# A change to a kernel

A Trainium2 kernel in raw Bass. Each change is traced through the code before it is run; then its result is given, and at the end why.

## The inputs

From the reference program:

~~~python
kernel_name = 'mk_macaron_d2_jaxref_r4_87f14c'
~~~

The reference program's inputs, by name, type and shape:

~~~text
L0_attn_x: float32 [4, 1024, 256]
L0_attn_W_qkv: float32 [768, 256]
L0_attn_W_o: float32 [256, 256]
L0_ffn_W_router: float32 [256, 4]
L0_ffn_W1: float32 [4, 256, 1024]
L0_ffn_b1: float32 [4, 1024]
L0_ffn_Wo: float32 [1024, 256]
L0_ffn_bo: float32 [256]
L0_ffn_ln_gamma: float32 [256]
L0_ffn_ln_beta: float32 [256]
L1_attn_Wqkv: float32 [256, 768]
L1_attn_bqkv: float32 [768]
L1_attn_gamma_q: float32 [256]
L1_attn_beta_q: float32 [256]
L1_attn_gamma_k: float32 [256]
L1_attn_beta_k: float32 [256]
L1_attn_Wo: float32 [256, 256]
L1_attn_bo: float32 [256]
L1_ffn_w_gate: float32 [704, 256]
L1_ffn_w_up: float32 [704, 256]
L1_ffn_w_down: float32 [256, 704]
~~~

## The kernel

This version passes the check below. Parts that the changes do not touch are left out, as marked.

~~~python
from contextlib import ExitStack
import concourse.bass as bass
from concourse import mybir
F32 = mybir.dt.float32
BF16 = mybir.dt.bfloat16
I32 = mybir.dt.int32
U32 = mybir.dt.uint32
ALU = mybir.AluOpType
ACT = mybir.ActivationFunctionType
AX = mybir.AxisListType
P = 128
BATCH, SEQ, D = 4, 1024, 256
TOKENS = BATCH * SEQ
TILES = TOKENS // P
BT = SEQ // P
KD = D // P
HEADS, HD = 16, 16
# ... lines 18 to 25 left out
BLOCK = 16
LN_EPS = 1e-5
# ... lines 28 to 31 left out
def pipeline(eng, n, stages, unroll=2):
    deepest = max(stage[0] for stage in stages)
    head = -(-(deepest + 2) // unroll) * unroll
    tail = n - n % unroll
    def step(s, static, phase):
        for k, stage, *every in stages:
            p = (phase - k) % unroll
            if (not static or 0 <= s - k < n) and (not every or p % every[0] == 0):
                stage(s - k, p)
    for s in range(min(head, n + deepest)):
        step(s, True, s % unroll)
    if tail > head:
        with eng.Fori(head, tail - unroll + 1, unroll) as s:
            for u in range(unroll):
                step(s + u if u else s, False, u)
    for s in range(max(tail, head), n + deepest):
        step(s, True, s % unroll)
def reuse(eng, sem, t, per=1, back=2):
    if not isinstance(t, int) or t >= back:
        eng.wait_ge(sem, (t - back + 1) * per)
class Chain:
    def __init__(self, eng, sem, per, pause=None, tiles=1):
        self.eng, self.sem, self.per, self.pause, self.tiles = eng, sem, per, pause, tiles
    def at(self, t):
        self.base, self.n = t * self.per, 0
        return self
    def done(self, ins):
        self.n += 1
        assert self.n <= self.per * self.tiles
        ins.then_inc(self.sem, 1)
    def link(self, ins):
        self.done(ins)
        self.eng.wait_ge(self.sem, self.base + self.n)
    def end(self):
        assert self.n == self.per * self.tiles, self.n
class Store:
    pass
def take_moments(dve, c, x, stats, moments, eps):
    dve.memset(c.pause, 0.0)
    c.link(dve.bn_stats(stats, x))
# ... lines 72 to 77 stand in the diff
    loaded, made, zeroed = sem("setup_loaded"), sem("setup_made"), sem("setup_zeroed")
    filled = sem("setup_slots_filled")
    with nc.Block() as block:
        LOADS = 12
        @block.sync
        def _(sp):
            x = st.x_in.rearrange("(t p) d -> p t d", p=P)
            for q in range(4):
                sp.dma_start(st.X[:, q * 8:q * 8 + 8, :], x[:, q * 8:q * 8 + 8, :]).then_inc(loaded, 16)
            sp.dma_start(st.w_router[:], st.router_in.rearrange("(k p) e -> p k e", p=P)).then_inc(loaded, 16)
            for row, src in ((st.bo_moe, st.bo_in), (st.gamma, st.gamma_in), (st.beta, st.beta_in)):
                sp.dma_start(row[:], src.partition_broadcast(P)).then_inc(loaded, 16)
            for w, src in ((st.wo_attn, st.wo_attn_in),):
# ... lines 91 to 100 left out
        def _(pool):
            pool.memset(st.ident[:], 0.0).then_inc(made, 1)
# ... lines 103 to 108 left out
            pool.memset(st.minus_half[:], -0.5).then_inc(made, 1)
            pool.memset(st.half[:], 0.5).then_inc(made, 1)
# ... lines 111 to 130 left out
        def _(dve):
            dve.memset(st.zeros[:], 0.0).then_inc(zeroed, 1)
            dve.wait_ge(loaded, 16 * LOADS)
            dve.tensor_scalar(st.gamma[:], st.gamma[:], 0.5, None, ALU.mult).then_inc(zeroed, 1)
            dve.tensor_scalar(st.beta[:], st.beta[:], 0.5, None, ALU.mult).then_inc(zeroed, 1)
def route_phase(nc, st, sem, tag, after_attention):
    normed, turned, evacuated = sem(tag + "normed"), sem(tag + "turned"), sem(tag + "evacuated")
    moment, rooted = sem(tag + "moment"), sem(tag + "rooted")
# ... lines 139 to 142 left out
    MOMENTS = 4 if after_attention else 3
    with ExitStack() as ctx:
        sb = lambda n, s, d=F32: ctx.enter_context(nc.sbuf_tensor(tag + n, s, d))
        ps = lambda n, s, d=F32: ctx.enter_context(nc.psum_tensor(tag + n, s, d))
        xn = [sb(f"xn{i}", [P, D]) for i in (0, 1)]
        stats = [sb(f"stats{i}", [P, 6]) for i in (0, 1)]
        moments = [sb(f"moments{i}", [P, 2]) for i in (0, 1)]
        rstd = [sb(f"rstd{i}", [P, 1]) for i in (0, 1)]
        xnT = [sb(f"xnT{i}", [P, KD, P]) for i in (0, 1)]
# ... lines 152 to 166 left out
        psT = [ps(f"psT{i}", [P, 512]) for i in (0, 1)]
        psL = [ps(f"psL{i}", [P, 512]) for i in (0, 1)]
        psA = [ps(f"psA{i}", [P, 512]) for i in (0, 1)]
# ... lines 170 to 173 left out
        def _(sp):
            if after_attention:
                with sp.Fori(0, BATCH) as b:
                    with sp.Fori(0, BT - 1, 2) as pair:
                        for p in (0, 1):
                            sp.wait_ge(ot_used, b * BT + pair + p + 1)
# ... lines 180 to 182 left out
        def _(dve):
            chain = Chain(dve, moment, MOMENTS, st.pause[:])
            def measure(t, p):
# ... lines 186 to 192 left out
            def norm(t, p):
                dve.wait_ge(rooted, t + 1)
                reuse(dve, turned, t)
                reuse(dve, kept, t)
                normalize(dve, xn[p][:], st.X[:, t, :], moments[p][:], rstd[p][:]).then_inc(normed, 1)
# ... lines 198 to 229 left out
            for e in range(EXPERTS):
                base = rank[:, e, :]
                ins = dve.scalar_tensor_tensor(out=filled[:, e, :], in0=first[:, e:e + 1].broadcast_to([P, TILES]),
# ... lines 233 to 247 left out
        def _(act):
            def evacuate(t, p):
                act.wait_ge(turned, t + 1)
                reuse(act, logit, t)
                act.activation(xnT[p][:].rearrange("p k q -> p (k q)"), psT[p][:, 0:D],
                               ACT.Copy).then_inc(evacuated, 1)
            pipeline(act, TILES, [(0, evacuate)])
        @block.gpsimd
        def _(pool):
            def root(t, p):
                pool.wait_ge(moment, MOMENTS * (t + 1))
                reuse(pool, normed, t)
                pool.tensor_tensor(rstd[p][:], moments[p][:, 1:2], st.minus_half[:], ALU.pow).then_inc(rooted, 1)
# ... lines 261 to 271 left out
        def _(pe):
            def project(t, p):
# ... lines 274 to 281 left out
            def turn(t, p):
# ... lines 283 to 302 left out
def expert_phase(nc, st, sem, tag):
    names = ("turned evacuated up biased gelu gturned gevac down out rooted normed scaled").split()
    turned, evacuated, up, biased, gelu, gturned, gevac, down, out, rooted, normed, scaled = (sem(tag + n) for n in names)
# ... lines 306 to 310 left out
    with ExitStack() as ctx:
        sb = lambda n, s, d=F32: ctx.enter_context(nc.sbuf_tensor(tag + n, s, d))
        ps = lambda n, s, d=F32: ctx.enter_context(nc.psum_tensor(tag + n, s, d))
# ... lines 314 to 322 left out
        stats = [sb(f"stats{i}", [P, 6]) for i in (0, 1)]
        moments = [sb(f"moments{i}", [P, 2]) for i in (0, 1)]
        rstd = [sb(f"rstd{i}", [P, 1]) for i in (0, 1)]
        psT = [ps(f"psT{i}", [P, 512]) for i in (0, 1)]
# ... lines 327 to 346 left out
        def _(pe):
            pe.wait_ge(w_in, 16)
            def turn(t, p):
# ... lines 350 to 378 left out
        def _(act):
            def evacuate(t, p):
# ... lines 381 to 394 left out
        def _(dve):
# ... lines 396 to 411 left out
            def norm(t, p):
# ... lines 413 to 416 left out
        def _(pool):
            chain = Chain(pool, scaled, SCALE)
            def root(t, p):
# ... lines 420 to 437 left out
def qkv_phase(nc, st, sem, tag):
    names = "moment rooted normed turned evacuated qk high rest cut v v_out".split()
    moment, rooted, normed, turned, evacuated, qk, high, rest, cut, v_ready, v_out = (sem(tag + n) for n in names)
    stored = [sem(tag + f"stored{i}") for i in (0, 1)]
    G = 4
    NG = TILES // G
    CH = 2 * D // P
    MOMENTS = 4
    with ExitStack() as ctx:
        sb = lambda n, s, d=F32: ctx.enter_context(nc.sbuf_tensor(tag + n, s, d))
        ps = lambda n, s, d=F32: ctx.enter_context(nc.psum_tensor(tag + n, s, d))
        stats = [sb(f"stats{i}", [P, 6]) for i in (0, 1)]
        moments = [sb(f"moments{i}", [P, G, 2]) for i in (0, 1)]
        rstd = [sb(f"rstd{i}", [P, G]) for i in (0, 1)]
        xn = [sb(f"xn{i}", [P, G, D]) for i in (0, 1)]
        xnT = [sb(f"xnT{i}", [P, KD, G * P]) for i in (0, 1)]
# ... lines 454 to 457 left out
        psT = [ps(f"psT{i}", [P, 512]) for i in (0, 1)]
        psQ = [ps(f"psQ{i}", [P, 512]) for i in (0, 1)]
# ... lines 460 to 462 left out
        def _(dve):
            chain = Chain(dve, moment, MOMENTS * G, st.pause[:])
            def measure(g, p):
# ... lines 466 to 472 left out
            def norm(g, p):
# ... lines 474 to 490 left out
        def _(pool):
            def root(g, p):
# ... lines 493 to 505 left out
        def _(sp):
            def store(g, p):
                for c in range(CH):
                    sp.wait_ge(cut, g * CH + c + 1)
                    side, half = c // KD, c % KD
# ... lines 511 to 518 left out
        def _(pe):
            def turn(g, p):
# ... lines 521 to 528 left out
            def project(g, p):
# ... lines 530 to 546 left out
        def _(act):
            def evacuate(g, p):
# ... lines 549 to 567 left out
def attention_phase(nc, st, sem, tag):
# ... lines 569 to 580 left out
    with ExitStack() as ctx:
        sb = lambda n, s, d=F32: ctx.enter_context(nc.sbuf_tensor(tag + n, s, d))
        ps = lambda n, s, d=F32: ctx.enter_context(nc.psum_tensor(tag + n, s, d))
# ... lines 584 to 596 left out
        psO = ps("psO", [P, SEQ])
# ... lines 598 to 667 left out
        def _(pe):
# ... lines 669 to 703 left out
            def weigh(it, p, kt):
# ... lines 705 to 741 left out
        def _(dve):
# ... lines 743 to 750 left out
            def close_max(it, p):
                c = chain.at(it)
                dve.wait_ge(reduced, it * RING + UNITS)
                half = BT // 2
# ... lines 755 to 759 left out
                flat = neg_max[:].rearrange("p h t -> p (h t)")
# ... lines 761 to 768 left out
            def invert(it, p):
# ... lines 770 to 772 left out
                dve.reciprocal(ri[:], psO[:]).then_inc(inverted, 1)
# ... lines 774 to 789 left out
        def _(act):
            def pair(it, p):
# ... lines 792 to 796 left out
            def exps(it, p, kt):
                for h in range(HG):
                    v = kt * HG + h
                    act.wait_ge(raised, it * BT * HG + v + 1)
                    if h == 0 and (not opening(it) or kt >= 2):
                        act.wait_ge(weighted, it * BT + kt - 1)
                    act.activation(PT[v % (2 * HG)][:, kt * P:], psE[v % 2][:, kt * P:], ACT.Exp,
                                   scale=float(HD) ** -0.5).then_inc(expd, 1)
            def take_out(it, p):
                act.wait_ge(weighted, BT * (it + 1))
                if not opening(it):
                    act.wait_ge(scaled, it)
                act.activation(ou[:], psO[:], ACT.Copy).then_inc(o_out, 1)
# ... lines 810 to 821 left out
    c.link(dve.tensor_reduce(scale, x, AX.X, ALU.max, apply_absolute_value=True))
# ... lines 823 to 827 left out
    c.link(dve.scalar_tensor_tensor(out=v, in0=v, scalar=1.0 - 2.0 ** -24, in1=m, op0=ALU.mult, op1=ALU.add))
    return wide(scale)
def fp4_weights_phase(nc, st, sem):
    loaded, quant, turned, out = (sem("fw_" + n) for n in ("loaded", "quant", "turned", "out"))
    with ExitStack() as ctx:
        sb = lambda n, s, d=F32: ctx.enter_context(nc.sbuf_tensor("fw_" + n, s, d))
# ... lines 834 to 839 left out
        ps = [ctx.enter_context(nc.psum_tensor(f"fw_ps{i}", [P, 512], F32)) for i in (0, 1)]
# ... lines 841 to 846 left out
        def _(sp):
# ... lines 848 to 855 left out
            sp.dma_start(st.lin_w[:], st.lin_qkv_in.rearrange("(k p) f -> p k f", p=P)).then_inc(loaded, 16)
            sp.dma_start(st.lin_wo[:], st.lin_wo_in.rearrange("(k p) f -> p k f", p=P)).then_inc(loaded, 16)
            sp.wait_ge(loaded, 16 * 13)
        @block.vector
        def _(dve):
# ... lines 861 to 866 left out
            for i, w in enumerate(raw):
# ... lines 868 to 870 left out
                vv, mm = (a[:, 0:n].rearrange("p (b e) -> p b e", e=BLOCK) for a in (v, m))
                back = quantize(dve, c, x, vv, mm, scale[:, 0:n // BLOCK], inverse[:, 0:n // BLOCK])
# ... lines 873 to 876 left out
        def _(pe):
            for n, (i, r, k) in enumerate(pieces):
                pe.wait_ge(quant, STEPS * (i + 1))
                if n >= 2:
                    pe.wait_ge(turned, n - 1)
                    pe.wait_ge(out, 1 + n - 1)
                pe.transpose(ps[n % 2][:, 0:P], raw[i][:, r, k * P:(k + 1) * P], st.ident[:]).then_inc(turned, 1)
        @block.scalar
        def _(act):
            for n, (i, r, k) in enumerate(pieces):
                act.wait_ge(turned, n + 1)
# ... lines 888 to 892 left out
                act.activation(dst, ps[n % 2][:, 0:width], ACT.Copy).then_inc(out, 1)
def fp4_ffn_phase(nc, st, sem, tag):
    names = ("moment rooted normq xdone turned evacuated gated silu multiplied hquant hdone hturned hevac down "
             "added padded").split()
    (moment, rooted, normq, xdone, turned, evacuated, gated, silu, multiplied, hquant, hdone, hturned, hevac, down,
     added, padded) = (sem(tag + n) for n in names)
    MOMENTS, NORMQ, XD, SIL, HQ, HD2 = 3, 4, 1, 2, 7, 2
    XB, HB = D // BLOCK, FI // BLOCK
    with ExitStack() as ctx:
        sb = lambda n, s, d=F32: ctx.enter_context(nc.sbuf_tensor(tag + n, s, d))
        ps = lambda n, s, d=F32: ctx.enter_context(nc.psum_tensor(tag + n, s, d))
        stats = [sb(f"stats{i}", [P, 2, 6]) for i in (0, 1)]
        moments = [sb(f"moments{i}", [P, 2, 2]) for i in (0, 1)]
        rstd = [sb(f"rstd{i}", [P, 2]) for i in (0, 1)]
        xn = sb("xn", [P, 2 * D])
# ... lines 908 to 922 left out
        psT = ps("psT", [P, 512])
        psGate = ps("psGate", [P, 1024])
        psUp = ps("psUp", [P, 1024])
        psH = ps("psH", [P, 1024])
        psY = ps("psY", [P, 512])
        blocked = lambda a: a.rearrange("p (b e) -> p b e", e=BLOCK)
        block = ctx.enter_context(nc.Block())
        @block.vector
        def _(dve):
            moment_chain = Chain(dve, moment, MOMENTS, st.pause[:], tiles=2)
            x_chain = Chain(dve, normq, NORMQ, tiles=2)
            h_chain = Chain(dve, hquant, HQ)
            for i in (0, 1):
                dve.memset(hq[i][:, FI:], 0.0).then_inc(padded, 1)
# ... lines 937 to 950 stand in the diff
                dve.wait_ge(rooted, t + 2)
                reuse(dve, xdone, t, XD, back=4)
                normalize(dve, xn[:, 0:D], st.X[:, t, :], moments[i][:, 0, :], rstd[i][:, 0:1])
                c.link(normalize(dve, xn[:, D:], st.X[:, t + 1, :], moments[i][:, 1, :], rstd[i][:, 1:2]))
                quantize(dve, c, blocked(xn[:]), blocked(xv[i][:]), blocked(xm[i][:]), xscale[i][:], xinv[:])
                c.end()
            def quantize_h(t, p):
                c, i = h_chain.at(t), p % 2
                dve.wait_ge(multiplied, t + 1)
                reuse(dve, hdone, t, HD2)
                quantize(dve, c, blocked(h[i][:]), blocked(hv[i][:]), blocked(hm[i][:]), hscale[i][:], hinv[:])
                c.end()
            def add(t, p):
                dve.wait_ge(down, t + 1)
                dve.scalar_tensor_tensor(out=st.X[:, t, :], in0=psY[:, 0:D], scalar=0.5, in1=st.X[:, t, :],
                                         op0=ALU.mult, op1=ALU.add).then_inc(added, 1)
            pipeline(dve, TILES, [(6, quantize_h), (8, add), (0, measure, 2), (2, norm_quantize, 2)], unroll=4)
        @block.gpsimd
        def _(pool):
            x_chain = Chain(pool, xdone, XD, tiles=2)
            h_chain = Chain(pool, hdone, HD2)
            def root(t, p):
                pool.wait_ge(moment, MOMENTS * (t + 2))
                reuse(pool, normq, t, NORMQ, back=4)
                for j in (0, 1):
                    pool.tensor_tensor(rstd[p // 2][:, j:j + 1], moments[p // 2][:, j, 1:2], st.minus_half[:],
                                       ALU.pow).then_inc(rooted, 1)
# ... lines 978 to 985 left out
            def multiply(t, p):
                pool.wait_ge(silu, SIL * (t + 1))
                reuse(pool, hquant, t, HQ)
                pool.tensor_tensor(h[p % 2][:], up[p % 2][:], sil[p % 2][:], ALU.mult).then_inc(multiplied, 1)
# ... lines 990 to 999 left out
        def _(act):
            silu_chain = Chain(act, silu, SIL)
            def evacuate(t, p):
                act.wait_ge(turned, t + 1)
                reuse(act, gated, t)
                act.activation(xqT[p % 2][:].rearrange("p k q -> p (k q)"), psT[:, 0:D], ACT.Copy).then_inc(evacuated, 1)
# ... lines 1006 to 1012 left out
            def evacuate_h(t, p):
                act.wait_ge(hturned, t + 1)
                reuse(act, down, t)
                act.activation(hqT[p % 2][:].rearrange("p k q -> p (k q)"), psH[:, 0:KF * P], ACT.Copy).then_inc(hevac, 1)
            pipeline(act, TILES, [(5, gate), (7, evacuate_h), (4, evacuate)], unroll=4)
        @block.tensor
        def _(pe):
            pe.wait_ge(padded, 2)
            def turn(t, p):
                pe.wait_ge(xdone, XD * (t - p % 2 + 2))
                reuse(pe, evacuated, t, back=1)
                for k in range(KD):
                    mm = pe.transpose(psT[:, k * P:(k + 1) * P], xq[p // 2][:, p % 2, k * P:(k + 1) * P], st.ident[:])
                mm.then_inc(turned, 1)
            def gate_up(t, p):
                pe.wait_ge(evacuated, t + 1)
                reuse(pe, silu, t, SIL, back=1)
# ... lines 1030 to 1033 left out
                mm.then_inc(gated, 1)
            def turn_h(t, p):
                pe.wait_ge(hdone, HD2 * (t + 1))
                reuse(pe, hevac, t, back=1)
                for k in range(KF):
                    mm = pe.transpose(psH[:, k * P:(k + 1) * P], hq[p % 2][:, k * P:(k + 1) * P], st.ident[:])
                mm.then_inc(hturned, 1)
            def down_proj(t, p):
                pe.wait_ge(hevac, t + 1)
                reuse(pe, added, t, back=1)
                for k in range(KF):
                    mm = pe.matmul(psY[:, 0:D], hqT[p % 2][:, k, :], st.w_down[:, k, :], start=k == 0, stop=k == KF - 1)
                mm.then_inc(down, 1)
# ... lines 1047 to 1057 stand in the diff
    with ExitStack() as ctx:
# ... lines 1059 to 1067 stand in the diff
        halfq = two("halfq", [P, KD, 2, P])
        at = two("at", [P, ROWG, 512])
        keep = sb("keep", [P, TILES + 1])
        odd_even = sb("odd_even", [P, 2])
        bdmask = sb("bdmask", [P, KD * CW])
        causal = sb("causal", [P, P])
        state, fresh = sb("state", [P, KD * CW]), sb("fresh", [P, KD * CW])
        denom, y = sb("denom", [P, HEADS]), two("y", [P, D])
        yT = two("yT", [P, KD, P])
        psA = [ps(f"psA{i}", [P, 512]) for i in range(ROWG)]
        psT, psQ, psW, psO = (ps(n, [P, 512]) for n in ("psT", "psQ", "psW", "psO"))
        block = ctx.enter_context(nc.Block())
        def head_at(rg, c, e):
            return c * (HEADS // KD) + 2 * rg + e
        @block.gpsimd
# ... lines 1083 to 1097 stand in the diff
                                   pattern=[[0, HD]], channel_multiplier=1).then_inc(preset, 1)
                n += 1
                pool.wait_ge(preset, n)
                pool.affine_select(out=a, in_=a, compare_op=ALU.is_ge, fill=0.0, base=HD * b + HD - 1,
                                   pattern=[[0, HD]], channel_multiplier=-1).then_inc(preset, 1)
                n += 1
                pool.wait_ge(preset, n)
                for c in range(KD):
                    pool.tensor_copy(bdmask[:, c * CW + b * VW:c * CW + b * VW + HD], a).then_inc(preset, 1)
                    pool.tensor_copy(bdmask[:, c * CW + b * VW + HD:c * CW + (b + 1) * VW], a[:, 0:1]
                                     ).then_inc(preset, 1)
                n += 2 * KD
                pool.wait_ge(preset, n)
                e = odd_even[:, b % 2:b % 2 + 1]
                pool.tensor_tensor(e, e, a[:, 0:1], ALU.add).then_inc(preset, 1)
                n += 1
                pool.wait_ge(preset, n)
            pool.tensor_copy(causal[:], st.upper[:]).then_inc(preset, 1)
            n += 1
            pool.wait_ge(preset, n)
# ... lines 1118 to 1171 stand in the diff
            def bias_qkv(t, p):
# ... lines 1173 to 1193 stand in the diff
                dve.wait_ge(weighted, t + 1)
                reuse(dve, yturned, t)
# ... lines 1196 to 1202 stand in the diff
                dve.wait_ge(update, t + 1)
                state_chain.at(t).link(dve.scalar_tensor_tensor(
                    out=fresh[:], in0=psW[:, 0:KD * CW], scalar=keep[:, bass.ds(t + 1, 1)], in1=bdmask[:],
                    op0=ALU.mult, op1=ALU.mult))
            def advance(t, p):
                c = state_chain.at(t)
                c.n = 1
                dve.wait_ge(weighted, t + 1)
                dve.wait_ge(stated, STATED * t + 1)
                c.link(dve.scalar_tensor_tensor(out=state[:], in0=state[:], scalar=keep[:, bass.ds(t + 1, 1)],
# ... lines 1213 to 1225 stand in the diff
            act.wait_ge(preset, 1000)
# ... lines 1227 to 1251 stand in the diff
            def turn(t, p):
                pe.wait_ge(normed, t + 1)
                reuse(pe, kevac, t, KEVAC, back=3)
# ... lines 1255 to 1261 stand in the diff
                reuse(pe, masked, t, MASKED, back=1)
# ... lines 1263 to 1336 stand in the diff
    st.router_in = ins["router_in"]
    st.w1_in = ins["w1_in"]
    st.b1_in = ins["b1_in"]
    st.wo_moe_in = ins["wo_moe_in"]
    st.bo_in = ins["bo_in"]
    st.gamma_in = ins["gamma_in"]
    st.beta_in = ins["beta_in"]
    st.qkv_in = ins["qkv_in"]
    st.wo_attn_in = ins["wo_attn_in"]
    st.w_gate_in = ins["w_gate_in"]
    st.w_up_in = ins["w_up_in"]
    st.w_down_in = ins["w_down_in"]
    st.lin_qkv_in = ins["lin_qkv_in"]
    st.lin_b_in = ins["lin_b_in"]
    st.lin_gq_in = ins["lin_gq_in"]
    st.lin_bq_in = ins["lin_bq_in"]
    st.lin_gk_in = ins["lin_gk_in"]
    st.lin_bk_in = ins["lin_bk_in"]
    st.lin_wo_in = ins["lin_wo_in"]
    st.lin_bo_in = ins["lin_bo_in"]
    def run(phase, *args):
        own = []
        def sem(name):
            own.append(nc.alloc_semaphore(name))
            return own[-1]
# ... lines 1362 to 1364 left out
    st.sorted_x = nc.dram_tensor("sorted_x", [SLOTS * P, D], F32, kind="Internal").ap()
    st.sorted_y = nc.dram_tensor("sorted_y", [SLOTS * P, D], F32, kind="Internal").ap()
    st.qk_parts = nc.dram_tensor("qk_parts", [3, 2, ITS, HG * HD, SEQ], BF16, kind="Internal").ap()
    st.attn_t = nc.dram_tensor("attn_t", [BATCH, GROUPS, P, SEQ], F32, kind="Internal").ap()
    with ExitStack() as ctx:
        def sb(name, shape, dt=F32):
            return ctx.enter_context(nc.sbuf_tensor(name, shape, dt))
        st.X = sb("X", [P, TILES, D])
        st.ident = sb("ident", [P, P])
        st.ident_bf = sb("ident_bf", [P, P], BF16)
        st.ones = sb("ones", [P, P])
        st.upper = sb("upper", [P, P])
        st.hide_k_after_q = sb("hide_k_after_q", [P, P], BF16)
        st.hide_q_before_k = sb("hide_q_before_k", [P, P], BF16)
        st.pick_sum = sb("pick_sum", [P, P])
        st.zeros = sb("zeros", [P, D])
        st.minus_half = sb("minus_half", [P, 1])
        st.half = sb("half", [P, 1])
        st.pause = sb("pause", [P, 1])
        st.w_router = sb("w_router", [P, KD, EXPERTS])
        st.slot = sb("slot", [P, TILES], U32)
        st.expert_of = sb("expert_of", [P, SLOTS], I32)
        st.iota_i = sb("iota_i", [P, SLOTS], I32)
        st.iota_f = sb("iota_f", [P, SLOTS])
# ... lines 1389 to 1409 left out
        st.w_gate = sb("w_gate", [P, KD, FI])
        st.w_up = sb("w_up", [P, KD, FI])
        st.w_down = sb("w_down", [P, KF, D])
        st.lin_w = sb("lin_w", [P, KD, 3 * D])
        st.lin_wo = sb("lin_wo", [P, KD, D])
        st.lin_bias = sb("lin_bias", [P, 3 * D])
        st.lin_gamma = sb("lin_gamma", [P, 2 * D])
        st.lin_beta = sb("lin_beta", [P, 2 * D])
        st.lin_bo = sb("lin_bo", [P, D])
# ... lines 1419 to 1423 left out
def add_phase(nc, st, sem):
    added = sem("gathered_added")
    with nc.Block() as block:
        @block.vector
        def _(dve):
            dve.tensor_tensor(st.X[:], st.X[:], st.gathered[:], ALU.add).then_inc(added, 1)
            dve.wait_ge(added, 1)
def finish_phase(nc, st, sem, out):
    written = sem("written")
    with nc.Block() as block:
        @block.sync
        def _(sp):
            y = out.rearrange("(t p) d -> p t d", p=P)
            for q in range(4):
                sp.dma_start(y[:, q * 8:q * 8 + 8, :], st.X[:, q * 8:q * 8 + 8, :]).then_inc(written, 16)
            sp.wait_ge(written, 16 * 4)
def kernel(**inputs):
# ... lines 1441 to 1472 left out
    ins = {k: nc.dram_tensor(k, v.shape, _mybir.dt.from_np(v.dtype), kind="ExternalInput").ap()
# ... lines 1474 to 1478 left out
~~~

## The check

Each version is built for the chip and then run in the instruction-level simulator with its race detector on. The run must end, and the outputs must be finite and agree with the reference within bounds. A version can fail by a data race, a semaphore race, a deadlock, NaN or inf, wrong values, a read of memory that it has not written, or a refusal by the build. The simulator fills memory that was never written with NaN and refuses most reads of bytes that still belong to an earlier tile.

## Change 1, to the kernel above

~~~diff
--- before.py
+++ after.py
@@ -72,6 +72,15 @@
     dve.memset(c.pause, 0.0)
     c.link(dve.bn_aggr(moments, stats))
     c.done(dve.tensor_scalar(moments[:, 1:2], moments[:, 1:2], eps, None, ALU.add))
+def take_moments_of_pair(dve, c, X, t, stats, moments, eps):
+    dve.memset(c.pause, 0.0)
+    c.done(dve.bn_stats(stats[:, 0, :], X[:, t, :]))
+    c.link(dve.bn_stats(stats[:, 1, :], X[:, t + 1, :]))
+    dve.memset(c.pause, 0.0)
+    c.done(dve.bn_aggr(moments[:, 0, :], stats[:, 0, :]))
+    c.link(dve.bn_aggr(moments[:, 1, :], stats[:, 1, :]))
+    for j in (0, 1):
+        c.done(dve.tensor_scalar(moments[:, j, 1:2], moments[:, j, 1:2], eps, None, ALU.add))
 def normalize(dve, xn, x, moments, rstd):
     return dve.tensor_scalar(xn, x, moments[:, 0:1], rstd, ALU.subtract, ALU.mult)
 def setup_phase(nc, st, sem):
@@ -937,14 +946,7 @@
             def measure(t, p):
                 c, i = moment_chain.at(t), p // 2
                 reuse(dve, rooted, t, back=4)
-                dve.memset(c.pause, 0.0)
-                c.done(dve.bn_stats(stats[i][:, 0, :], st.X[:, t, :]))
-                c.link(dve.bn_stats(stats[i][:, 1, :], st.X[:, t + 1, :]))
-                dve.memset(c.pause, 0.0)
-                c.done(dve.bn_aggr(moments[i][:, 0, :], stats[i][:, 0, :]))
-                c.link(dve.bn_aggr(moments[i][:, 1, :], stats[i][:, 1, :]))
-                c.done(dve.tensor_scalar(moments[i][:, 0, 1:2], moments[i][:, 0, 1:2], LN_EPS, None, ALU.add))
-                c.done(dve.tensor_scalar(moments[i][:, 1, 1:2], moments[i][:, 1, 1:2], LN_EPS, None, ALU.add))
+                take_moments_of_pair(dve, c, st.X, t, stats[i], moments[i], LN_EPS)
                 c.end()
             def norm_quantize(t, p):
                 c, i = x_chain.at(t), p // 2
@@ -1047,11 +1049,11 @@
             pipeline(pe, TILES, [(5, gate_up), (7, turn_h), (4, turn), (8, down_proj)], unroll=4)
 def linear_attention_phase(nc, st, sem, tag):
     names = ("moment rooted normed turned evacuated qkv biased rooted2 scaled affine squared kturned kevac "
-             "pairs masked weighted update stated divided yturned yevac out added preset").split()
+             "pairs masked weighted update stated divided yturned yevac out added shifted preset").split()
     (moment, rooted, normed, turned, evacuated, qkv, biased, rooted2, scaled, affine, squared, kturned, kevac,
      pairs, masked, weighted, update, stated, divided, yturned, yevac, out, added,
-     preset) = (sem(tag + n) for n in names)
-    MOMENTS, BIAS, SCALED, AFFINE, KEVAC, MASKED, STATED, DIVIDED, ADDED = 3, 7, 4, 2, 3, 4, 2, 3, 2
+     shifted, preset) = (sem(tag + n) for n in names)
+    MOMENTS, BIAS, SCALED, AFFINE, KEVAC, MASKED, STATED, DIVIDED, ADDED = 3, 7, 4, 2, 3, 4, 2, 3, 1
     VW = HD + 1
     CW = HEADS // KD * VW
     ROWG = 4
@@ -1059,9 +1061,9 @@
         sb = lambda n, s, d=F32: ctx.enter_context(nc.sbuf_tensor(tag + n, s, d))
         ps = lambda n, s, d=F32: ctx.enter_context(nc.psum_tensor(tag + n, s, d))
         two = lambda n, s, d=F32: [sb(f"{n}{i}", s, d) for i in (0, 1)]
-        stats, moments, rstd = two("stats", [P, 6]), two("moments", [P, 2]), two("rstd", [P, 1])
-        xn, xnT = two("xn", [P, D]), two("xnT", [P, KD, P])
-        qk, vv = two("qk", [P, 2, D]), two("vv", [P, HEADS, VW])
+        stats, moments, rstd = two("stats", [P, 2, 6]), two("moments", [P, 2, 2]), two("rstd", [P, 2])
+        xn, xnT = two("xn", [P, 2, D]), two("xnT", [P, KD, P])
+        qk, vv = two("qk", [P, 2, D]), [sb(f"vv{i}", [P, HEADS, VW]) for i in range(4)]
         stats2, moments2, rstd2 = two("stats2", [P, 2, 6]), two("moments2", [P, 2, 2]), two("rstd2", [P, 2])
         qn, ker = two("qn", [P, 2, D]), two("ker", [P, 2, D])
         kerT = two("kerT", [P, 2, KD, P])
@@ -1083,15 +1085,15 @@
         def _(pool):
             pool.memset(odd_even[:], 0.0).then_inc(preset, 1)
             pool.memset(bdmask[:], 0.0).then_inc(preset, 1)
-            for i in (0, 1):
+            for i in range(4):
                 pool.memset(vv[i][:], 1.0).then_inc(preset, 1)
             pool.memset(state[:], 0.0).then_inc(preset, 1)
             pool.memset(keep[:], 1.0).then_inc(preset, 1)
-            pool.wait_ge(preset, 6)
+            pool.wait_ge(preset, 8)
             pool.memset(keep[:, 0:TILES + 1:BT], 0.0).then_inc(preset, 1)
             pool.memset(y[0][:, 0:P], 1.0).then_inc(preset, 1)
-            pool.wait_ge(preset, 8)
-            n = 8
+            pool.wait_ge(preset, 10)
+            n = 10
             for b in range(HEADS // KD):
                 a = y[0][:, b * HD:(b + 1) * HD]
                 pool.affine_select(out=a, in_=a, compare_op=ALU.is_ge, fill=0.0, base=-HD * b,
@@ -1118,54 +1120,61 @@
             pool.sem_inc(preset, 1000)
             affine_chain = Chain(pool, affine, AFFINE)
             def root(t, p):
-                pool.wait_ge(moment, MOMENTS * (t + 1))
-                reuse(pool, normed, t)
-                pool.tensor_tensor(rstd[p][:], moments[p][:, 1:2], st.minus_half[:], ALU.pow).then_inc(rooted, 1)
+                pool.wait_ge(moment, MOMENTS * (t + 2))
+                reuse(pool, normed, t, back=4)
+                for j in (0, 1):
+                    pool.tensor_tensor(rstd[p // 2][:, j:j + 1], moments[p // 2][:, j, 1:2], st.minus_half[:],
+                                       ALU.pow).then_inc(rooted, 1)
+            def shift(t, p):
+                pool.wait_ge(normed, t - p % 2 + 2)
+                pool.tensor_tensor(st.X[:, t, :], st.X[:, t, :], st.lin_bo[:], ALU.add).then_inc(shifted, 1)
             def root_qk(t, p):
                 pool.wait_ge(biased, BIAS * (t + 1))
                 reuse(pool, scaled, t, SCALED)
-                pool.tensor_tensor(rstd2[p][:], moments2[p][:, :, 1], st.half[:].broadcast_to([P, 2]),
+                pool.tensor_tensor(rstd2[p % 2][:], moments2[p % 2][:, :, 1], st.half[:].broadcast_to([P, 2]),
                                    ALU.pow).then_inc(rooted2, 1)
             def affine_qk(t, p):
                 c = affine_chain.at(t)
                 pool.wait_ge(scaled, SCALED * (t + 1))
-                flat = qn[p][:].rearrange("p a d -> p (a d)")
+                flat = qn[p % 2][:].rearrange("p a d -> p (a d)")
                 c.link(pool.tensor_tensor(flat, flat, st.lin_gamma[:], ALU.mult))
                 c.done(pool.tensor_tensor(flat, flat, st.lin_beta[:], ALU.add))
                 c.end()
-            pipeline(pool, TILES, [(0, root), (2, root_qk), (3, affine_qk)])
+            pipeline(pool, TILES, [(5, affine_qk), (4, root_qk), (3, shift), (1, root, 2)], unroll=4)
         @block.vector
         def _(dve):
-            moment_chain = Chain(dve, moment, MOMENTS, st.pause[:])
+            moment_chain = Chain(dve, moment, MOMENTS, st.pause[:], tiles=2)
             bias_chain = Chain(dve, biased, BIAS)
             scale_chain, mask_chain = Chain(dve, scaled, SCALED), Chain(dve, masked, MASKED)
             state_chain, divide_chain = Chain(dve, stated, STATED), Chain(dve, divided, DIVIDED)
-            add_chain = Chain(dve, added, ADDED)
             dve.wait_ge(preset, 1000)
             def measure(t, p):
-                c = moment_chain.at(t)
-                reuse(dve, rooted, t)
-                take_moments(dve, c, st.X[:, t, :], stats[p][:], moments[p][:], LN_EPS)
+                c, i = moment_chain.at(t), p // 2
+                reuse(dve, rooted, t, back=4)
+                take_moments_of_pair(dve, c, st.X, t, stats[i], moments[i], LN_EPS)
                 c.end()
             def norm(t, p):
-                dve.wait_ge(rooted, t + 1)
-                reuse(dve, turned, t)
-                normalize(dve, xn[p][:], st.X[:, t, :], moments[p][:], rstd[p][:]).then_inc(normed, 1)
+                i = p // 2
+                dve.wait_ge(rooted, t + 2)
+                reuse(dve, turned, t, back=3)
+                for j in (0, 1):
+                    normalize(dve, xn[i][:, j, :], st.X[:, t + j if j else t, :], moments[i][:, j, :],
+                              rstd[i][:, j:j + 1]).then_inc(normed, 1)
             def scale_qk(t, p):
                 c = scale_chain.at(t)
                 dve.wait_ge(rooted2, t + 1)
                 reuse(dve, squared, t)
-                c.link(dve.tensor_scalar(rstd2[p][:], rstd2[p][:], 1e-6, None, ALU.add))
-                c.link(dve.reciprocal(rstd2[p][:], rstd2[p][:]))
+                c.link(dve.tensor_scalar(rstd2[p % 2][:], rstd2[p % 2][:], 1e-6, None, ALU.add))
+                c.link(dve.reciprocal(rstd2[p % 2][:], rstd2[p % 2][:]))
                 for a in (0, 1):
-                    c.done(normalize(dve, qn[p][:, a, :], qk[p][:, a, :], moments2[p][:, a, :], rstd2[p][:, a:a + 1]))
+                    c.done(normalize(dve, qn[p % 2][:, a, :], qk[p % 2][:, a, :], moments2[p % 2][:, a, :], rstd2[p % 2][:, a:a + 1]))
                 c.end()
             def mask_pairs(t, p):
                 c = mask_chain.at(t)
                 dve.wait_ge(pairs, t + 1)
                 reuse(dve, weighted, t)
                 for rg in range(ROWG):
-                    c.done(dve.tensor_tensor(at[p][:, rg, :].rearrange("p (a q) -> p a q", a=4),
+                    c.done(dve.tensor_tensor(at[p % 2][:, rg, :].rearrange("p (a q) -> p a q", a=4),
                                              psA[rg][:].rearrange("p (a q) -> p a q", a=4),
                                              causal[:].unsqueeze(1).broadcast_to([P, 4, P]), ALU.mult))
                 c.end()
@@ -1173,21 +1182,21 @@
                 c = bias_chain.at(t)
                 dve.wait_ge(qkv, t + 1)
                 reuse(dve, scaled, t, SCALED)
-                reuse(dve, weighted, t)
-                reuse(dve, update, t)
-                c.done(dve.tensor_tensor(qk[p][:].rearrange("p a d -> p (a d)"), psQ[:], st.lin_bias[:, 0:2 * D],
+                reuse(dve, weighted, t, back=4)
+                reuse(dve, update, t, back=4)
+                c.done(dve.tensor_tensor(qk[p % 2][:].rearrange("p a d -> p (a d)"), psQ[:], st.lin_bias[:, 0:2 * D],
                                          ALU.add))
                 c.link(dve.tensor_tensor(vv[p][:, :, 0:HD], psW[:, 0:D].rearrange("p (h d) -> p h d", d=HD),
                                          st.lin_bias[:, 2 * D:].rearrange("p (h d) -> p h d", d=HD), ALU.add))
                 dve.memset(st.pause[:], 0.0)
                 for a in (0, 1):
-                    ins = dve.bn_stats(stats2[p][:, a, :], qk[p][:, a, :])
+                    ins = dve.bn_stats(stats2[p % 2][:, a, :], qk[p % 2][:, a, :])
                     (c.link if a else c.done)(ins)
                 dve.memset(st.pause[:], 0.0)
                 for a in (0, 1):
-                    ins = dve.bn_aggr(moments2[p][:, a, :], stats2[p][:, a, :])
+                    ins = dve.bn_aggr(moments2[p % 2][:, a, :], stats2[p % 2][:, a, :])
                     (c.link if a else c.done)(ins)
-                c.done(dve.tensor_scalar(moments2[p][:, :, 1], moments2[p][:, :, 1], D / (D - 1.0), None, ALU.mult))
+                c.done(dve.tensor_scalar(moments2[p % 2][:, :, 1], moments2[p % 2][:, :, 1], D / (D - 1.0), None, ALU.mult))
                 c.end()
             def divide(t, p):
                 c = divide_chain.at(t)
@@ -1196,7 +1205,7 @@
                 o = psO[:, 0:KD * CW].rearrange("p (h w) -> p h w", w=VW)
                 c.link(dve.tensor_scalar(denom[:], o[:, :, HD], 1e-6, None, ALU.add))
                 c.link(dve.reciprocal(denom[:], denom[:]))
-                c.done(dve.tensor_tensor(y[p][:].rearrange("p (h d) -> p h d", d=HD), o[:, :, 0:HD],
+                c.done(dve.tensor_tensor(y[p % 2][:].rearrange("p (h d) -> p h d", d=HD), o[:, :, 0:HD],
                                          denom[:].unsqueeze(2).broadcast_to([P, HEADS, HD]), ALU.mult))
                 c.end()
             def take_update(t, p):
@@ -1213,13 +1222,11 @@
                                                 in1=fresh[:], op0=ALU.mult, op1=ALU.add))
                 c.end()
             def add(t, p):
-                c = add_chain.at(t)
                 dve.wait_ge(out, t + 1)
-                c.link(dve.tensor_tensor(st.X[:, t, :], psW[:, 0:D], st.X[:, t, :], ALU.add))
-                c.done(dve.tensor_tensor(st.X[:, t, :], st.X[:, t, :], st.lin_bo[:], ALU.add))
-                c.end()
-            pipeline(dve, TILES, [(0, measure), (1, norm), (4, take_update), (3, scale_qk), (4, mask_pairs), (2, bias_qkv),
-                                  (4, divide), (4, advance), (6, add)])
+                dve.wait_ge(shifted, t + 1)
+                dve.tensor_tensor(st.X[:, t, :], psW[:, 0:D], st.X[:, t, :], ALU.add).then_inc(added, 1)
+            pipeline(dve, TILES, [(7, take_update), (5, scale_qk), (7, mask_pairs), (4, bias_qkv), (7, divide),
+                                  (7, advance), (9, add), (0, measure, 2), (2, norm, 2)], unroll=4)
         @block.scalar
         def _(act):
             kevac_chain = Chain(act, kevac, KEVAC)
@@ -1227,25 +1234,25 @@
             def evacuate(t, p):
                 act.wait_ge(turned, t + 1)
                 reuse(act, qkv, t)
-                act.activation(xnT[p][:].rearrange("p k q -> p (k q)"), psT[:, 0:D], ACT.Copy).then_inc(evacuated, 1)
+                act.activation(xnT[p % 2][:].rearrange("p k q -> p (k q)"), psT[:, 0:D], ACT.Copy).then_inc(evacuated, 1)
             def square(t, p):
                 act.wait_ge(affine, AFFINE * (t + 1))
                 reuse(act, update, t)
-                act.activation(ker[p][:], qn[p][:], ACT.Square).then_inc(squared, 1)
+                act.activation(ker[p % 2][:], qn[p % 2][:], ACT.Square).then_inc(squared, 1)
             def evacuate_ker(t, p):
                 c = kevac_chain.at(t)
                 act.wait_ge(kturned, t + 1)
                 reuse(act, weighted, t)
-                c.done(act.activation(kerT[p][:].rearrange("p a k q -> p (a k q)"), psT[:], ACT.Copy))
+                c.done(act.activation(kerT[p % 2][:].rearrange("p a k q -> p (a k q)"), psT[:], ACT.Copy))
                 for e in (0, 1):
-                    c.done(act.activation(halfq[p][:, :, e, :], psT[:, 0:D].rearrange("p (k q) -> p k q", k=KD),
+                    c.done(act.activation(halfq[p % 2][:, :, e, :], psT[:, 0:D].rearrange("p (k q) -> p k q", k=KD),
                                           ACT.Copy, scale=odd_even[:, e:e + 1]))
                 c.end()
             def evacuate_y(t, p):
                 act.wait_ge(yturned, t + 1)
                 reuse(act, out, t)
-                act.activation(yT[p][:].rearrange("p k q -> p (k q)"), psT[:, 0:D], ACT.Copy).then_inc(yevac, 1)
-            pipeline(act, TILES, [(0, evacuate), (4, evacuate_y), (2, square), (2, evacuate_ker)])
+                act.activation(yT[p % 2][:].rearrange("p k q -> p (k q)"), psT[:, 0:D], ACT.Copy).then_inc(yevac, 1)
+            pipeline(act, TILES, [(6, evacuate_ker), (3, evacuate), (8, evacuate_y), (5, square)], unroll=4)
         @block.tensor
         def _(pe):
             pe.wait_ge(preset, 1000)
@@ -1255,7 +1262,7 @@
                 if isinstance(t, int) and 1 <= t < 3:
                     pe.wait_ge(evacuated, t)
                 for k in range(KD):
-                    mm = pe.transpose(psT[:, k * P:(k + 1) * P], xn[p][:, k * P:(k + 1) * P], st.ident[:])
+                    mm = pe.transpose(psT[:, k * P:(k + 1) * P], xn[p // 2][:, p % 2, k * P:(k + 1) * P], st.ident[:])
                 mm.then_inc(turned, 1)
             def pair(t, p):
                 pe.wait_ge(kevac, KEVAC * (t + 1))
@@ -1263,74 +1270,76 @@
                 for c in range(KD):
                     for rg in range(ROWG):
                         rows = slice(32 * rg, 32 * rg + 32)
-                        mm = pe.matmul(psA[rg][:, c * 2 * P:(c + 1) * 2 * P], kerT[p][rows, 1, c, :],
-                                       halfq[p][rows, c, :, :].rearrange("p e q -> p (e q)"), start=True, stop=True)
+                        mm = pe.matmul(psA[rg][:, c * 2 * P:(c + 1) * 2 * P], kerT[p % 2][rows, 1, c, :],
+                                       halfq[p % 2][rows, c, :, :].rearrange("p e q -> p (e q)"), start=True, stop=True)
                 mm.then_inc(pairs, 1)
             def project(t, p):
                 pe.wait_ge(evacuated, t + 1)
                 if not isinstance(t, int) or t >= 1:
                     pe.wait_ge(biased, BIAS * (t - 1) + 1)
-                if not isinstance(t, int) or t >= 2:
-                    pe.wait_ge(stated, STATED * (t - 2) + 1)
-                elif t == 1:
-                    pe.wait_ge(biased, BIAS)
+                if not isinstance(t, int) or t >= 3:
+                    pe.wait_ge(stated, STATED * (t - 3) + 1)
+                elif t >= 1:
+                    pe.wait_ge(biased, BIAS * (t - 1) + 2)
                 for k in range(KD):
-                    pe.matmul(psQ[:], xnT[p][:, k, :], st.lin_w[:, k, 0:2 * D], start=k == 0, stop=k == KD - 1)
+                    pe.matmul(psQ[:], xnT[p % 2][:, k, :], st.lin_w[:, k, 0:2 * D], start=k == 0, stop=k == KD - 1)
                 for k in range(KD):
-                    mm = pe.matmul(psW[:, 0:D], xnT[p][:, k, :], st.lin_w[:, k, 2 * D:], start=k == 0, stop=k == KD - 1)
+                    mm = pe.matmul(psW[:, 0:D], xnT[p % 2][:, k, :], st.lin_w[:, k, 2 * D:], start=k == 0, stop=k == KD - 1)
                 mm.then_inc(qkv, 1)
             def weigh(t, p):
                 pe.wait_ge(masked, MASKED * (t + 1))
                 reuse(pe, divided, t, DIVIDED, back=1)
                 reuse(pe, stated, t, STATED, back=1)
                 for c in range(KD):
-                    pe.matmul(psO[:, c * CW:(c + 1) * CW], kerT[p][:, 0, c, :], state[:, c * CW:(c + 1) * CW],
+                    pe.matmul(psO[:, c * CW:(c + 1) * CW], kerT[p % 2][:, 0, c, :], state[:, c * CW:(c + 1) * CW],
                               start=c == 0, stop=False, skip_group_check=True)
                 for rg in range(ROWG):
                     for c in range(KD):
                         for e in (0, 1):
                             h = head_at(rg, c, e)
-                            mm = pe.matmul(psO[:, h * VW:(h + 1) * VW], at[p][:, rg, (2 * c + e) * P:(2 * c + e + 1) * P],
+                            mm = pe.matmul(psO[:, h * VW:(h + 1) * VW], at[p % 2][:, rg, (2 * c + e) * P:(2 * c + e + 1) * P],
                                            vv[p][:, h, :], start=False, stop=True, skip_group_check=True)
                 mm.then_inc(weighted, 1)
             def updates(t, p):
                 reuse(pe, added, t, ADDED, back=3)
                 if isinstance(t, int) and t < 3:
-                    pe.wait_ge(biased, BIAS * (t + 2))
+                    pe.wait_ge(biased, BIAS * (t + 2) + 2)
                 for c in range(KD):
-                    mm = pe.matmul(psW[:, c * CW:(c + 1) * CW], ker[p][:, 1, c * P:(c + 1) * P],
+                    mm = pe.matmul(psW[:, c * CW:(c + 1) * CW], ker[p % 2][:, 1, c * P:(c + 1) * P],
                                    vv[p][:, c * (HEADS // KD):(c + 1) * (HEADS // KD), :].rearrange("p h w -> p (h w)"),
                                    start=c == 0, stop=True, skip_group_check=True)
                 mm.then_inc(update, 1)
             def out_proj(t, p):
                 pe.wait_ge(yevac, t + 1)
-                pe.wait_ge(biased, BIAS * (min(t + 5, TILES) if isinstance(t, int) else t + 5))
-                if isinstance(t, int) and t + 4 >= TILES:
-                    pe.wait_ge(stated, STATED * min(t + 3, TILES))
-                if isinstance(t, int) and t + 2 >= TILES:
+                pe.wait_ge(biased, BIAS * (min(t + 5, TILES - 1) if isinstance(t, int) else t + 5) + 2)
+                if isinstance(t, int) and t + 5 >= TILES:
+                    pe.wait_ge(stated, STATED * min(t + 3, TILES - 1) + 1)
+                if isinstance(t, int) and t + 3 >= TILES:
                     pe.wait_ge(added, ADDED * t)
                 for k in range(KD):
-                    mm = pe.matmul(psW[:, 0:D], yT[p][:, k, :], st.lin_wo[:, k, :], start=k == 0, stop=k == KD - 1)
+                    mm = pe.matmul(psW[:, 0:D], yT[p % 2][:, k, :], st.lin_wo[:, k, :], start=k == 0, stop=k == KD - 1)
                 mm.then_inc(out, 1)
             def turn_y(t, p):
                 pe.wait_ge(divided, DIVIDED * (t + 1))
-                pe.wait_ge(evacuated, min(t + 5, TILES) if isinstance(t, int) else t + 5)
-                if isinstance(t, int) and t + 4 >= TILES:
-                    pe.wait_ge(kevac, KEVAC * min(t + 2, TILES))
+                pe.wait_ge(evacuated, min(t + 6, TILES) if isinstance(t, int) else t + 6)
+                if isinstance(t, int) and t + 5 >= TILES:
+                    pe.wait_ge(kevac, KEVAC * min(t + 3, TILES))
+                if isinstance(t, int) and t + 2 >= TILES:
+                    pe.wait_ge(yevac, t)
                 for k in range(KD):
-                    mm = pe.transpose(psT[:, k * P:(k + 1) * P], y[p][:, k * P:(k + 1) * P], st.ident[:])
+                    mm = pe.transpose(psT[:, k * P:(k + 1) * P], y[p % 2][:, k * P:(k + 1) * P], st.ident[:])
                 mm.then_inc(yturned, 1)
             def turn_ker(t, p):
                 pe.wait_ge(squared, t + 1)
                 pe.wait_ge(evacuated, min(t + 3, TILES) if isinstance(t, int) else t + 3)
-                reuse(pe, yevac, t)
+                reuse(pe, yevac, t, back=3)
                 for a in (0, 1):
                     for k in range(KD):
                         mm = pe.transpose(psT[:, (a * KD + k) * P:(a * KD + k + 1) * P],
-                                          ker[p][:, a, k * P:(k + 1) * P], st.ident[:])
+                                          ker[p % 2][:, a, k * P:(k + 1) * P], st.ident[:])
                 mm.then_inc(kturned, 1)
-            pipeline(pe, TILES, [(0, turn), (3, updates), (3, pair), (1, project), (3, weigh), (5, out_proj),
-                                 (4, turn_y), (2, turn_ker)])
+            pipeline(pe, TILES, [(6, turn_ker), (7, updates), (7, pair), (3, turn), (4, project), (8, turn_y),
+                                 (7, weigh), (9, out_proj)], unroll=4)
 def build(nc, ins, out):
     st = Store()
     st.x_in = ins["x_in"]
~~~

### Trace

1. The diff in order.
 - `take_moments_of_pair`: factored helper with the same instructions as fp4 `measure`.
 - fp4 `measure`: calls the helper.
 - Semaphores: `shifted` added; `ADDED` 2 to 1.
 - Buffers: stats, moments, rstd and xn are paired (two slots of two tiles); vv has four slots.
 - Preset: counts 6/8/8 become 8/10/10.
 - Pool: root by pairs, new `shift` on st.X, order 5,4,3,1, unroll 4.
 - Vector: pair measure/norm, vv[p] with back=4, add waits on `shifted`, stages 7,5,7,4,7,7,9,0,2.
 - Scalar: stages 6,3,8,5.
 - Tensor: stages 6,7,7,3,4,8,7,9, with new waits on psT and psW.

2. Preset. Memsets: odd_even, bdmask, 4 vv, state, keep = 8; then keep columns and y[0] = 10, so n=10 matches. The final value is about 10 + 8*(1+1+4+1) + 1 = 67, and `sem_inc(preset, 1000)` follows the last wait, so `wait_ge(preset, 1000)` is met only after it.

3. Pair chain. `MOMENTS=3`, tiles=2. The helper increments 2 (stats), 2 (aggr), 2 (adds) = 6. `link` waits for base+2, then base+4. With t even, base is 3t. Root waits 3(t+2) = base+6. The helper's `link` between stats and aggr waits for both stats. In fp4 the instructions are unchanged.

4. Pipeline arithmetic. TILES=32, unroll 4. Vector's deepest is 9, so head = ceil(11/4)*4 = 12; the loop takes s=12..31, then 32..40. Stage phase p=(u-k)%4 equals t mod 4. Paired stages run when p is even; offsets 0, 2 and Pool's 1 give even t. `every` holds statically too. t+1 never passes 31. In Tensor the deepest stage is 9, head 12. In Scalar it is 8, head 12.

5. Vector norm at t: rooted >= t+2, two increments per pair. `reuse(turned, t, back=3)` waits turned >= t-2 for t>=3 (t=4: 2). xn[i] last held tiles t-4, t-3, whose turns give turned = t-2. Correct. Turn(t) waits normed >= t+1; each normalize increments once in order. Root reuse: normed >= t-3+... for t>=4, (t-4+1) = t-3. rstd[i] was used by norm of t-4 and t-3, which needs t-2. Does this cover the second normalize? Root(t) also waits moment >= 3(t+2), the end of measure(t). Vector issues measure(t) at s=t and norm(t-4) at s=t-2, but issue order is not completion. Measure(t) waits on its own links (bn_stats of t at base+2), and a semaphore count in order on Vector follows completion of earlier Vector instructions: the Trainium skill (PSUM) calls the Vector queue strict FIFO. fp4's root uses normq, which has per 4 with back=4 under the same shape, with pair counting 4(t-3). The same question for moments: measure(t) overwrites moments[i], read by norm(t-4) on the same engine, and `bn_aggr` writes only after measure(t)'s link on bn_stats (base+2), which covers that read. `reuse(rooted, back=4)` gives rooted >= t-3, while both roots of the pair end at t-2.

6. That gap for measure: root(t-4) makes rooted t-3 then t-2. However norm(t-4) waited rooted >= t-2 on Vector before, at s=t-2. So the moments slot is free. For root: normed t-3 only says the first normalize is done; the second, reading rstd[:,1], is earlier on Vector than measure(t)'s instructions, whose completion Pool awaits. In-order completion on one engine orders it. Shift(t-3) on Pool at s=t precedes root(t) at s=t+1 and waits normed >= t-2 (p%2==1: t-3-1+2). That orders it by an exact semaphore wait.

7. `shift`: t even waits normed >= t+2, t odd >= t+1, both the pair's end. At t=1: 2. It writes X[t], read by norm and by bn_stats; both are earlier on Vector. Add waits shifted >= t+1. Pool operands are SBUF only. lin_bo is added to X before psW; addition order changes rounding only. Measure of later tiles reads other columns of X.

8. psT on Tensor at step s, in order: turn_ker(s-6), turn(s-3), turn_y(s-8). Evacuations on Scalar at step s: evacuate_ker(s-6), evacuate(s-3), evacuate_y(s-8). turn_ker(t) at s=t+6 follows turn_y(t-3) and turn(t+2): waits evacuated t+3 and yevac t-2, both exact. turn(t) follows turn_ker(t-3): kevac 3(t-2), exact by back=3. For t<3, evacuated >= t holds the previous turn. turn_y(t) follows turn(t+5): evacuated t+6, exact. At t=27, turn(32) does not exist: min gives 32, and the prior is turn_ker(29): kevac 3*30, exact. At t=30 nothing else: the prior is turn_y(29), yevac 30, exact.

9. psW on Tensor at step s: updates(s-7), project(s-4), out_proj(s-9). updates(t) follows out_proj(t-3): added >= t-2, exact. For t=0,1,2 the prior is project(t+2): biased 7(t+2)+2, the second increment, exact. project(t) follows updates(t-3): stated 2(t-3)+1, take_update, exact; t=1,2 wait the previous bias. psQ: biased 7(t-1)+1, exact. out_proj(t) follows project(t+5): biased 7(t+5)+2, exact. At t=27, min(32,31)=31, and the prior is updates(29): stated 2*30-... = min(30,31)*2+1 = 61. Take_update of tile 29 gives 2*29+1 = 59. Is 61 reachable? It is take_update(30).

10. Resolving step 9's count: at t=27, s=36, `updates(s-7)` is tile 29, and `min(t+3, 31)` = 30, so 2*30+1 = 61 needs take_update(30), if STATED*tile+1 is the increment. But updates(30) is issued on Tensor at s=37, after out_proj(27).11. Following it. In `take_update`, `state_chain.at(t).link(...)` brings stated to 2t+1; `advance` sets `c.n = 1` and brings it to 2t+2. Take_update(29) gives 59, advance(29) gives 60. Reaching 61 needs take_update(30), which waits `update >= 31`. Only `updates(30)`'s `then_inc(update, 1)` supplies that, at Tensor step 37. out_proj(27) is at step 36 on the same queue, and a wait holds everything behind it. Vector meanwhile reaches `add(27)` at its step 36, waiting `out >= 28`, also from out_proj(27). The guard `t + 5 >= TILES` is true for t=27, and 27 is a static int because the tail steps are unrolled with plain integers. For t<=26 the wait is absent, so this is first met at t=27.

12. Could another source raise stated? The printed increments are only the two per tile. The old form waited `STATED * min(t + 3, TILES)` = 2*30 = 60 there, meaning tile t+2 complete. The new `+ 1` on the same t+3 asks one increment beyond it.

13. Remaining places. vv[p] with four slots: bias(t) waits weighted and update >= t-3, exact. qk[p%2] waits scaled for t-2. Square(t) waits update >= t-1, and turn_ker(t-2) precedes updates(t-2) on Tensor. In the middle, project(t) at step t+4 waits stated 2(t-3)+1: updates(t-3) is earlier in that step, with no cycle. turn_ker(t) waits squared t+1: Scalar does square(t) at t+5, after evacuate(t+2) at the same step, available from Tensor step t+5. SBUF growth is about 2 vv slots (2.1 KiB), xn (2 KiB) and small items.

14. Weighing: the middle runs closed in counts; PSUM reuse waits are exact. The fault met on every schedule is out_proj(27) waiting for stated 61, which only work queued behind it can produce. The forecast is a deadlock near the end of the linear attention phase.

Verdict before the run: it deadlocks (chance of passing: 3 in 100).

### Result

The version deadlocked.

~~~text
DeadlockException: Deadlock detected!
simulate(): machine quiescent with 13 timeline(s) still parked — deadlock:
  Core 0: PE waits for DVE, DVE waits for PE.
  The program has branches, so an instruction said to be still to come may never run.
  Core 0: PE is stuck at I-14396 (Matmult, kernel.py:1320): l_stated (Sem117) is 60 and must be >= 61. DVE I-13148 (TensorScalarPtr, kernel.py:1213) would add 1, but comes 2 instructions after I-13145, where DVE is stuck; 3 more instructions would add to it.
  Core 0: DVE is stuck at I-13145 (EventSemaphore, just before kernel.py:1227): l_out (Sem121) is 27 and must be >= 28. PE I-14397 (Matmult, kernel.py:1320) would add 1, but comes 1 instruction after I-14396, where PE is stuck; 4 more instructions would add to it.
  Core 0: PL is stuck at I-14526 (EventSemaphore, just before kernel.py:1372): barrier_Pool_Activation_PE_DVE_SP_gather (Sem96) is 1 and must be >= 4. PE I-14519 (Drain, just after kernel.py:1320) would add 1, but comes 94 instructions after I-14396, where PE is stuck; 22 more instructions would add to it.
  Core 0: ACT is stuck at I-13440 (EventSemaphore, just before kernel.py:1246): l_kturned (Sem111) is 31 and must be >= 32. PE I-14404 (Matmult, kernel.py:1338) would add 1, but comes 6 instructions after I-14396, where PE is stuck.
  Core 0: SP is stuck at I-14524 (EventSemaphore): barrier_Pool_Activation_PE_DVE_SP_release (Sem97) is 0 and must be >= 1. PL I-14527 (EventSemapho
~~~

## Trying a fix

Steps 10 and 11 found this: PE at `l_stated` 60 of 61, DVE at `l_out` 27 of 28. The repair must await `take_update(t + 2)`, the last reader of psW: `min(t + 2, TILES - 1)` gives 59, 61, 63. The printed `kevac` and `biased` bounds count correctly.

~~~diff
--- before.py
+++ after.py
@@ -1314,5 +1314,5 @@
                 pe.wait_ge(biased, BIAS * (min(t + 5, TILES - 1) if isinstance(t, int) else t + 5) + 2)
                 if isinstance(t, int) and t + 5 >= TILES:
-                    pe.wait_ge(stated, STATED * min(t + 3, TILES - 1) + 1)
+                    pe.wait_ge(stated, STATED * min(t + 2, TILES - 1) + 1)
                 if isinstance(t, int) and t + 3 >= TILES:
                     pe.wait_ge(added, ADDED * t)
~~~

For `out_proj(27)`, (28) and (29) the counts 59, 61 and 63 come from updates already issued in the same Tensor step, so the cycle opens. For tiles 30 and 31 the count stays 63, and `added` guards the previous projection. No buffer or increment changes. The residual risk is a race or wrong tail value hidden by the early stop; the printed psT and psW waits leave that small. Chance of passing: 93 in 100.

The patched version passed the check.

The pass confirms that the psW counts of the last `out_proj` steps can be met and that the detector saw no race there; the patched version was not run on a chip. The patch cures the fault: each count now comes from `take_update` of a tile whose `updates` is queued ahead of the wait, and each read of `psW` is still awaited. It gives up no overlap and no part of the change. The wait is redundant at t=30 and t=31, where `added` guards the previous projection. No other printed place needs the same mending.

## Why change 1 failed

The rule comes from the code: a wait must not need work queued behind it on the same engine. The old stages put `updates(t + 2)` and `out_proj(t)` in one Tensor step too. There `STATED * min(t + 3, TILES)` asked for both increments of tile t+2, so it was met; the added `+ 1` on the same index moved it to the next tile at t=27 and t=28. At t=29 the bound `TILES - 1` already gave the right count, 63.

A chip would hang too: the cycle is in the program's own semaphores, and the Trainium skill's page on debugging hangs names unsatisfiable waits as a cause (not run).

The trace in hindsight. The forecast was right, by the real cause; steps 10 and 11 decided it.

Step 12 is false in "The old form waited `STATED * min(t + 3, TILES)` = 2*30 = 60 there". The old guard was `t + 4 >= TILES`, and 27+4 = 31, so at t=27 the old code had no such wait; it began at t=28 with 2*31 = 62.

The result settles step 12's doubt whether anything else raises `stated` to 61: nothing before the stop did. The patched version, which differs in one line, supports the closures of steps 2 to 9 by its pass.

To carry over. When pipeline offsets are shifted and a drain-step wait is rewritten, find the last stage instance queued ahead on that engine and check that the static-tail target is at least the increment that frees that instance's buffer and needs nothing that only work queued behind the wait can produce, starting at the first t the guard admits. A larger count is still met if work queued ahead produces it, as the old wait for both increments shows.
